# A change to a kernel

A Trainium2 kernel in raw Bass. Each change is traced through the code before it is run; then its result is given, and at the end why.

## The inputs

From the reference program:

~~~python
kernel_name = 'mk_dlrm_tower_d1_rec_r8_13f8ab'
~~~

The reference program's inputs, by name, type and shape:

~~~text
dense_ctx: float32 [2048, 16]
ids: int32 [2048, 27]
tbl_0: float32 [125000, 128]
tbl_1: float32 [1000, 128]
tbl_2: float32 [1250, 128]
tbl_3: float32 [1250, 128]
tbl_4: float32 [12500, 128]
tbl_5: float32 [1000, 128]
tbl_6: float32 [12500, 128]
tbl_7: float32 [1000, 128]
tbl_8: float32 [1000, 128]
tbl_9: float32 [1250, 128]
tbl_10: float32 [1250, 128]
tbl_11: float32 [12500, 128]
tbl_12: float32 [12500, 128]
tbl_13: float32 [1000, 128]
tbl_14: float32 [12500, 128]
tbl_15: float32 [12500, 128]
tbl_16: float32 [1000, 128]
tbl_17: float32 [1250, 128]
tbl_18: float32 [1000, 128]
tbl_19: float32 [1000, 128]
tbl_20: float32 [1000, 128]
tbl_21: float32 [1250, 128]
tbl_22: float32 [1000, 128]
tbl_23: float32 [12500, 128]
tbl_24: float32 [1250, 128]
tbl_25: float32 [1000, 128]
tbl_26: float32 [12500, 128]
W_top1: float32 [367, 512]
b_top1: float32 [512]
W_top2: float32 [512, 256]
b_top2: float32 [256]
W_top3: float32 [256, 1]
~~~

## The kernel

This version passes the check below.

~~~python
from contextlib import ExitStack
import concourse.bass as bass
from concourse import mybir
F32 = mybir.dt.float32
F32R = mybir.dt.float32r
I32 = mybir.dt.int32
ALU = mybir.AluOpType
ACT = mybir.ActivationFunctionType
P = 128
BATCH, NF, D = 2048, 27, 128
DENSE = 16
H1, H2 = 512, 256
ROWS = 1000
ONEHOT = [1, 5, 7, 8, 13, 16]
GATHERED = [f for f in range(NF) if f not in ONEHOT]
FEATURE = GATHERED + ONEHOT
TILES = BATCH // P
PAIRS = TILES // 2
PB = 2 * P
SLOTS = 32
Q = P // SLOTS
GW = (Q - 1) * SLOTS + NF
HALF = NF // 2
NB = HALF + 1
KT = -(-NB // Q)
BANK = 512
GPB = BANK // P
CB = 2
CHUNKS = P // (Q * GPB * CB)
O1, O2 = H1 // P, H2 // P
LAST_R, LAST_T = HALF // KT, HALF % KT
DENSE_P = SLOTS * LAST_R + HALF
NX, NGATH = len(ONEHOT), len(GATHERED)
RT = -(-ROWS // P)
GROUP = 3
GROUPS = [list(range(s, min(s + GROUP, NGATH))) for s in range(0, NGATH, GROUP)]
NG = len(GROUPS)
def ring_order():
    order = []
    for g in range(max(NG, NX)):
        order += [("A", g)] * (g < NG) + [("X", g)] * (g < NX)
    return order + [("B", g) for g in range(NG)]
def k_rows(t):
    return P if t <= LAST_T else SLOTS * LAST_R
RING = ring_order()
SELECTS = 2
EARLY = 1
NR = len(RING)
A_END = NR - NG
assert NGATH % GROUP == 0
assert NR % 2 == 0 and NX % 2 == 0
def build(nc, dense_t, ids, ids_t, low_half, tables, w1, b1, w2, b2, w3, out):
    with ExitStack() as ctx:
        def sb(name, shape, dt=F32):
            return ctx.enter_context(nc.sbuf_tensor(name, shape, dt))
        def psum(name, shape):
            return ctx.enter_context(nc.psum_tensor(name, shape, F32))
        def sem(name):
            return ctx.enter_context(nc.semaphore(name))
        ident = sb("ident", [P, P])
        idx = [sb(f"idx{h}", [P, NF], I32) for h in range(2)]
        e = [sb(f"e{h}", [P, NGATH, D]) for h in range(2)]
        eT = sb("eT", [P, 2, P, SLOTS])
        row_i = sb("row_i", [P, RT], I32)
        row_f = sb("row_f", [P, RT])
        ids_x = sb("ids_x", [P, NX, PB], I32)
        raw = [sb(f"raw{n}", [P, RT, D]) for n in range(2)]
        hi = sb("hi", [P, NX, RT, D], F32R)
        lo = sb("lo", [P, NX, RT, D], F32R)
        oh = [sb(f"oh{n}", [P, RT, PB], F32R) for n in range(2)]
        z = sb("z", [P, 2, KT, PB])
        from_low = sb("from_low", [P, KT], I32)
        w1_sb = sb("w1_sb", [P, KT, H1])
        w2_sb = sb("w2_sb", [P, O1, H2])
        w3_sb = sb("w3_sb", [P, O2])
        b1_sb = sb("b1_sb", [P, O1])
        b2_sb = sb("b2_sb", [P, O2])
        h1 = sb("h1", [P, O1, PB])
        h2 = sb("h2", [P, O2, PB])
        y = sb("y", [1, P + BATCH])
        ring_ps = [psum(f"ring_ps{n}", [P, BANK // P, P]) for n in range(2)]
        gram_ps = [psum(f"gram_ps{n}", [P, CB, BANK]) for n in range(2)]
        mlp_ps = [psum(f"mlp_ps{n}", [P, 2, PB]) for n in range(2)]
        s_w = sem("weights_loaded")
        s_b = sem("biases_loaded")
        s_raw = [sem(f"raw{n}_loaded") for n in range(2)]
        s_split = sem("table_split")
        s_hi = sem("table_high_part")
        s_dense = sem("dense_loaded")
        s_ids = [sem(f"ids{h}_loaded") for h in range(2)]
        s_idx = sem("ids_x_loaded")
        s_gath = [[sem(f"gathered{h}_{g}") for g in range(NG)] for h in range(2)]
        s_go = sem("gather_begun")
        s_zero = sem("pads_zeroed")
        s_id0 = sem("ident_zeroed")
        s_ident = sem("ident_ready")
        s_row = sem("row_numbers")
        s_rowf = sem("row_numbers_float")
        s_oh = sem("onehot_ready")
        s_ring = sem("ring_bank_filled")
        s_ev = sem("ring_bank_evacuated")
        s_gram = sem("gram_chunk_ready")
        s_extv = sem("gram_chunk_extracted_by_vector")
        s_exta = sem("gram_chunk_extracted_by_scalar")
        s_vgo = sem("selection_begun")
        s_mask = sem("mask_loaded")
        s_sel = sem("z_part_selected")
        s_l1 = sem("layer1_bank_ready")
        s_h1 = sem("h1_bank_ready")
        s_l2 = sem("layer2_ready")
        s_h2 = sem("h2_ready")
        s_l3 = sem("layer3_ready")
        s_y = sem("y_ready")
        s_out = sem("out_stored")
        zin = z[:, 1]
        dense_rows = zin[DENSE_P:DENSE_P + DENSE, LAST_T, :]
        def rows_of(k):
            return min(P, ROWS - k * P)
        def place(h):
            return P * (1 - h)
        def extract(copy, quads, c, h):
            n = CHUNKS * h + c
            b0 = place(h) + c * CB * GPB * Q
            samples = z[:, :, :, b0:b0 + CB * GPB * Q].rearrange("p v t (g q) -> p q g v t", q=Q)
            products = gram_ps[n % 2][:, :, :].rearrange("p a (g c) -> p (a g) c", c=P)
            for q in quads:
                own = products[SLOTS * q:SLOTS * q + NF, :, q * NF:(q + 1) * NF]
                for r in range(LAST_R + 1):
                    nt = min(KT, HALF - KT * r)
                    pairs = bass.AP(own.tensor, own.offset + KT * r,
                                    [list(own.ap[0]), list(own.ap[1]), [HALF + 1, 2], [1, nt]])
                    copy(samples[SLOTS * r:SLOTS * r + NF, q, :, :, 0:nt], pairs)
                last = copy(samples[SLOTS * LAST_R:SLOTS * LAST_R + HALF, q, :, 1, LAST_T],
                            products[SLOTS * q:SLOTS * q + HALF, :, q * NF + HALF])
            return last
        block = ctx.enter_context(nc.Block())
        @block.sync
        def _(sp):
            def load_ids(h, tile):
                sp.dma_start(idx[h][:, :], ids[bass.ds(tile * P, P), :]).then_inc(s_ids[h], 16)
            def gathers_done(h, i):
                for g in range(NG):
                    sp.wait_ge(s_gath[h][g], 16 * GROUP * (i + 1))
            def load_ids_x(i):
                sp.dma_start(ids_x[:, :, :], ids_t[:, bass.ds(i * PB, PB)].partition_broadcast(P)).then_inc(s_idx, 16)
            load_ids(0, 0)
            load_ids(1, 1)
            load_ids_x(0)
            sp.dma_start(from_low[:, :], low_half).then_inc(s_mask, 16)
            for u, f in enumerate(ONEHOT):
                if u >= 2:
                    sp.wait_ge(s_split, u - 1)
                full = ROWS // P
                sp.dma_start(raw[u % 2][:, 0:full, :],
                             tables[f][0:full * P, :].rearrange("(k p) d -> p k d", p=P)).then_inc(s_raw[u % 2], 16)
                sp.dma_start(raw[u % 2][0:ROWS - full * P, full, :],
                             tables[f][full * P:ROWS, :]).then_inc(s_raw[u % 2], 16)
            sp.wait_ge(s_zero, 2)
            sp.dma_start(dense_rows[:, P:PB], dense_t[:, 0:P]).then_inc(s_dense, 16)
            with sp.Fori(1, PAIRS) as i:
                gathers_done(0, i - 1)
                load_ids(0, 2 * i)
                sp.wait_ge(s_oh, NX * i)
                load_ids_x(i)
                gathers_done(1, i - 1)
                load_ids(1, 2 * i + 1)
                sp.wait_ge(s_l1, 2 * i)
                sp.dma_start(dense_rows, dense_t[:, bass.ds(i * PB - P, PB)]).then_inc(s_dense, 16)
            sp.wait_ge(s_l1, 2 * PAIRS)
            sp.dma_start(dense_rows[:, 0:P], dense_t[:, BATCH - P:BATCH]).then_inc(s_dense, 16)
            sp.wait_ge(s_y, PAIRS + 1)
            sp.dma_start(out.rearrange("b o -> o b"), y[:, P:P + BATCH]).then_inc(s_out, 16)
            sp.wait_ge(s_out, 16)
        @block.gpsimd
        def _(pool):
            def gather_tile(h, i, first=False):
                pool.wait_ge(s_ids[h], 16 * (i + 1))
                nc.gpsimd.sem_inc(s_go, 1)
                for g, group in enumerate(GROUPS):
                    if not first:
                        pool.wait_ge(s_ring, NR * (i - 1) + RING.index(("AB"[h], g)) + 1)
                        nc.gpsimd.sem_inc(s_go, 1)
                    for s in group:
                        f = FEATURE[s]
                        pool.indirect_dma_start(
                            out=e[h][:, s, :], out_offset=None, in_=tables[f],
                            in_offset=bass.IndirectOffsetOnAxis(ap=idx[h][:, f:f + 1], axis=0),
                        ).then_inc(s_gath[h][g], 16)
            nc.gpsimd.memset(ident[:, :], 0.0).then_inc(s_id0, 1)
            nc.gpsimd.iota(row_i[:, :], pattern=[[P, RT]], base=0, channel_multiplier=1).then_inc(s_row, 1)
            pool.wait_ge(s_id0, 1)
            nc.gpsimd.affine_select(out=ident[:, :], in_=ident[:, :], compare_op=ALU.not_equal, fill=1.0,
                                    base=0, pattern=[[-1, P]], channel_multiplier=1).then_inc(s_ident, 1)
            gather_tile(0, 0, True)
            gather_tile(1, 0, True)
            with pool.Fori(1, PAIRS) as i:
                gather_tile(0, i)
                gather_tile(1, i)
        @block.tensor
        def _(pe):
            def fill(n, i, first):
                kind, g = RING[n]
                if not (first and n < 2):
                    pe.wait_ge(s_ev, NR * i + n - 1)
                if kind == "X":
                    pe.wait_ge(s_oh, NX * i + g + 1)
                    for k in range(RT):
                        rows = rows_of(k)
                        for part in (hi, lo):
                            last = nc.tensor.matmul(
                                ring_ps[n % 2][:, 0:2, :].rearrange("d a b -> d (a b)"),
                                part[0:rows, g, k, :], oh[g % 2][0:rows, k, :],
                                start=(k == 0 and part is hi), stop=(k == RT - 1 and part is lo))
                else:
                    h = "AB".index(kind)
                    pe.wait_ge(s_gath[h][g], 16 * len(GROUPS[g]) * (i + 1))
                    for k, s in enumerate(GROUPS[g]):
                        last = nc.tensor.transpose(ring_ps[n % 2][:, k, :], e[h][:, s, :], ident[:, :])
                last.then_inc(s_ring, 1)
            def gram_tile(h, i, first=False):
                pe.wait_ge(s_ev, NR * i + (A_END if h == 0 else NR))
                for c in range(CHUNKS):
                    n = CHUNKS * h + c
                    if not (first and n < 2):
                        pe.wait_ge(s_extv, 2 * CHUNKS * i + n - 1)
                        pe.wait_ge(s_exta, 2 * CHUNKS * i + n - 1)
                    for k in range(CB * GPB):
                        b = (c * CB * GPB + k) * Q
                        col = (k % GPB) * P
                        slots = eT[:, h, b:b + Q, :].rearrange("d q s -> d (q s)")[:, 0:GW]
                        last = nc.tensor.matmul(gram_ps[n % 2][0:GW, k // GPB, col:col + Q * NF], slots,
                                                eT[:, h, b:b + Q, 0:NF], start=True, stop=True)
                    last.then_inc(s_gram, 1)
            def layer1(m, half, cols):
                for o in range(2 * half, 2 * half + 2):
                    for t in range(KT):
                        last = nc.tensor.matmul(mlp_ps[half][:, o % 2, cols],
                                                w1_sb[0:k_rows(t), t, o * P:(o + 1) * P],
                                                zin[0:k_rows(t), t, cols],
                                                start=(t == 0), stop=(t == KT - 1))
                last.then_inc(s_l1, 1)
            def layer2(m, cols):
                pe.wait_ge(s_h1, 2 * (m + 1))
                for o in range(O2):
                    for k in range(O1):
                        last = nc.tensor.matmul(mlp_ps[0][:, o, cols], w2_sb[:, k, o * P:(o + 1) * P],
                                                h1[:, k, cols], start=(k == 0), stop=(k == O1 - 1))
                last.then_inc(s_l2, 1)
            def layer3(m, cols):
                pe.wait_ge(s_h2, m + 1)
                for k in range(O2):
                    last = nc.tensor.matmul(mlp_ps[1][0:1, 0, cols], w3_sb[:, k:k + 1], h2[:, k, cols],
                                            start=(k == 0), stop=(k == O2 - 1))
                last.then_inc(s_l3, 1)
            def step_b(i, first=False):
                cols = slice(0, PB)
                for g in range(EARLY):
                    fill(A_END + g, i, False)
                pe.wait_ge(s_sel, SELECTS * (2 * i + 1))
                pe.wait_ge(s_dense, 16 * (i + 1))
                if not first:
                    pe.wait_ge(s_h2, i)
                layer1(i, 0, cols)
                if not first:
                    pe.wait_ge(s_y, i)
                layer1(i, 1, cols)
                for g in range(EARLY, NG):
                    fill(A_END + g, i, False)
                layer2(i, cols)
            pe.wait_ge(s_ident, 1)
            for n in range(A_END):
                fill(n, 0, True)
            pe.wait_ge(s_zero, 2)
            gram_tile(0, 0, True)
            pe.wait_ge(s_w, 2 * 16)
            pe.wait_ge(s_b, 3 * 16)
            step_b(0, True)
            with pe.Fori(1, PAIRS) as i:
                gram_tile(1, i - 1)
                for n in range(A_END):
                    fill(n, i, False)
                layer3(i - 1, slice(0, PB))
                gram_tile(0, i)
                step_b(i)
            gram_tile(1, PAIRS - 1)
            layer3(PAIRS - 1, slice(0, PB))
            tail = slice(0, P)
            pe.wait_ge(s_sel, SELECTS * TILES)
            pe.wait_ge(s_dense, 16 * (PAIRS + 1))
            layer1(PAIRS, 0, tail)
            pe.wait_ge(s_y, PAIRS)
            layer1(PAIRS, 1, tail)
            layer2(PAIRS, tail)
            layer3(PAIRS, tail)
        @block.scalar
        def _(act):
            def evacuate(n, i):
                kind, g = RING[n]
                act.wait_ge(s_ring, NR * i + n + 1)
                if kind == "X":
                    nc.scalar.copy(eT[:, :, :, NGATH + g], ring_ps[n % 2][:, 0:2, :]).then_inc(s_ev, 1)
                else:
                    h, s, ns = "AB".index(kind), GROUPS[g][0], len(GROUPS[g])
                    nc.scalar.copy(eT[:, h, :, s:s + ns].rearrange("d b s -> d s b"),
                                   ring_ps[n % 2][:, 0:ns, :]).then_inc(s_ev, 1)
            def extract_tile(h, i):
                for c in range(CHUNKS):
                    act.wait_ge(s_gram, CHUNKS * (2 * i + h) + c + 1)
                    extract(nc.scalar.copy, (2, 3), c, h).then_inc(s_exta, 1)
            def relu1(m, half, cols):
                act.wait_ge(s_l1, 2 * m + half + 1)
                for o in range(2 * half, 2 * half + 2):
                    last = nc.scalar.activation(h1[:, o, cols], mlp_ps[half][:, o % 2, cols], ACT.Relu,
                                                bias=b1_sb[:, o:o + 1])
                last.then_inc(s_h1, 1)
            def relu2(m, cols):
                act.wait_ge(s_l2, m + 1)
                for o in range(O2):
                    last = nc.scalar.activation(h2[:, o, cols], mlp_ps[0][:, o, cols], ACT.Relu,
                                                bias=b2_sb[:, o:o + 1])
                last.then_inc(s_h2, 1)
            def output(m, samples, cols):
                act.wait_ge(s_l3, m + 1)
                nc.scalar.copy(y[:, samples], mlp_ps[1][0:1, 0, cols]).then_inc(s_y, 1)
            def step_b(i):
                cols = slice(0, PB)
                for g in range(EARLY):
                    evacuate(A_END + g, i)
                relu1(i, 0, cols)
                relu1(i, 1, cols)
                for g in range(EARLY, NG):
                    evacuate(A_END + g, i)
                relu2(i, cols)
            act.dma_start(b1_sb[:, :], b1).then_inc(s_b, 16)
            act.dma_start(b2_sb[:, :], b2).then_inc(s_b, 16)
            act.dma_start(w3_sb[:, :], w3).then_inc(s_b, 16)
            act.dma_start(w1_sb[:, :, :], w1).then_inc(s_w, 16)
            act.dma_start(w2_sb[:, :, :], w2.rearrange("(k p) o -> p k o", p=P)).then_inc(s_w, 16)
            for n in range(A_END):
                evacuate(n, 0)
            act.wait_ge(s_zero, 2)
            extract_tile(0, 0)
            act.wait_ge(s_b, 3 * 16)
            step_b(0)
            with act.Fori(1, PAIRS) as i:
                act.wait_ge(s_l1, 2 * i)
                extract_tile(1, i - 1)
                for n in range(A_END):
                    evacuate(n, i)
                output(i - 1, bass.ds((i - 1) * PB, PB), slice(0, PB))
                extract_tile(0, i)
                step_b(i)
            tail = slice(0, P)
            act.wait_ge(s_l1, 2 * PAIRS)
            extract_tile(1, PAIRS - 1)
            output(PAIRS - 1, slice(BATCH - PB, BATCH), slice(0, PB))
            relu1(PAIRS, 0, tail)
            relu1(PAIRS, 1, tail)
            relu2(PAIRS, tail)
            output(PAIRS, slice(BATCH, BATCH + P), tail)
        @block.vector
        def _(dve):
            def onehot(u, i):
                for k in range(RT):
                    last = nc.vector.tensor_scalar(oh[u % 2][0:rows_of(k), k, :], ids_x[0:rows_of(k), u, :],
                                                   row_f[0:rows_of(k), k:k + 1], None, ALU.is_equal)
                last.then_inc(s_oh, 1)
            def onehots(us, i, first=False):
                for u in us:
                    if u >= 2:
                        dve.wait_ge(s_ring, NR * i + RING.index(("X", u - 2)) + 1)
                    elif not first:
                        dve.wait_ge(s_ring, NR * (i - 1) + RING.index(("X", NX + u - 2)) + 1)
                    onehot(u, i)
            def extract_tile(h, i):
                for c in range(CHUNKS):
                    dve.wait_ge(s_gram, CHUNKS * (2 * i + h) + c + 1)
                    extract(nc.vector.tensor_copy, (0, 1), c, h).then_inc(s_extv, 1)
                    if (c + 1) % (CHUNKS // SELECTS) == 0:
                        select(h, i, c)
            def select(h, i, c):
                dve.wait_ge(s_extv, CHUNKS * (2 * i + h) + c + 1)
                dve.wait_ge(s_exta, CHUNKS * (2 * i + h) + c + 1)
                nc.vector.sem_inc(s_vgo, 1)
                nb = P // SELECTS
                b0 = place(h) + (c + 1) * P // CHUNKS - nb
                for rows, nt in ((slice(0, SLOTS * LAST_R), KT), (slice(SLOTS * LAST_R, P), LAST_T)):
                    last = nc.vector.copy_predicated(
                        z[rows, 1, 0:nt, b0:b0 + nb],
                        from_low[rows, 0:nt].rearrange("p (t b) -> p t b", b=1).to_broadcast([rows.stop - rows.start, nt, nb]),
                        z[rows, 0, 0:nt, b0:b0 + nb])
                last.then_inc(s_sel, 1)
            dve.wait_ge(s_row, 1)
            nc.vector.tensor_copy(row_f[:, :], row_i[:, :]).then_inc(s_rowf, 1)
            nc.vector.memset(eT[:, :, :, NF:SLOTS], 0.0).then_inc(s_zero, 1)
            nc.vector.memset(z[:, :, :, :], 0.0).then_inc(s_zero, 1)
            def split(u):
                dve.wait_ge(s_raw[u % 2], 32 * (u // 2 + 1))
                full = ROWS // P
                for n, (rows, tiles) in enumerate([(P, slice(0, full)), (ROWS - full * P, slice(full, RT))]):
                    nc.vector.tensor_copy(hi[0:rows, u, tiles, :], raw[u % 2][0:rows, tiles, :]).then_inc(s_hi, 1)
                for n, (rows, tiles) in enumerate([(P, slice(0, full)), (ROWS - full * P, slice(full, RT))]):
                    dve.wait_ge(s_hi, 2 * u + n + 1)
                    last = nc.vector.tensor_tensor(lo[0:rows, u, tiles, :], raw[u % 2][0:rows, tiles, :],
                                                   hi[0:rows, u, tiles, :].bitcast(F32), ALU.subtract)
                last.then_inc(s_split, 1)
            dve.wait_ge(s_rowf, 1)
            dve.wait_ge(s_idx, 16)
            for u in range(NX):
                split(u)
                onehots([u], 0, True)
            dve.wait_ge(s_zero, 2)
            dve.wait_ge(s_mask, 16)
            extract_tile(0, 0)
            with dve.Fori(1, PAIRS) as i:
                dve.wait_ge(s_idx, 16 * (i + 1))
                onehots(range(2), i)
                dve.wait_ge(s_l1, 2 * i)
                extract_tile(1, i - 1)
                onehots(range(2, NX), i)
                extract_tile(0, i)
            dve.wait_ge(s_l1, 2 * PAIRS)
            extract_tile(1, PAIRS - 1)
def kernel(**inputs):
    import numpy as np
    import concourse.bacc as bacc
    from concourse.bass_utils import run_bass_kernel_spmd
    nc = bacc.Bacc("TRN2", target_bir_lowering=False, num_devices=1)
    arrays = {}
    def dram(name, a):
        a = np.ascontiguousarray(a)
        arrays[name] = a
        return nc.dram_tensor(name, a.shape, mybir.dt.from_np(a.dtype), kind="ExternalInput").ap()
    w = np.asarray(inputs["W_top1"])
    def pair(a, b):
        fi, fj = sorted((FEATURE[a], FEATURE[b]))
        return w[fj * (fj - 1) // 2 + fi]
    w1 = np.zeros((P, KT, H1), w.dtype)
    low_half = np.zeros((P, KT), np.int32)
    for n in range(HALF):
        for i in range(NF):
            p, t = SLOTS * (n // KT) + i, n % KT
            low_half[p, t] = not n <= i <= n + HALF
            if i != n:
                w1[p, t] = pair(i, n if low_half[p, t] else n + HALF + 1)
    for i in range(HALF):
        w1[SLOTS * LAST_R + i, LAST_T] = pair(i, HALF)
    w1[DENSE_P:DENSE_P + DENSE, LAST_T] = w[NF * (NF - 1) // 2:]
    args = [
        dram("dense_t", np.asarray(inputs["dense_ctx"]).T),
        dram("ids", inputs["ids"]),
        dram("ids_t", np.asarray(inputs["ids"])[:, ONEHOT].T),
        dram("low_half", low_half),
        [dram(f"tbl_{f}", inputs[f"tbl_{f}"]) for f in range(NF)],
        dram("w1", w1),
        dram("b1", np.asarray(inputs["b_top1"]).reshape(O1, P).T),
        dram("w2", inputs["W_top2"]),
        dram("b2", np.asarray(inputs["b_top2"]).reshape(O2, P).T),
        dram("w3", np.asarray(inputs["W_top3"]).reshape(O2, P).T),
    ]
    out = nc.dram_tensor("out", (BATCH, 1), F32, kind="ExternalOutput").ap()
    build(nc, *args, out)
    r = run_bass_kernel_spmd(nc, [arrays], core_ids=[0])
    return r.results[0]["out"]
~~~

## The check

Each version is built for the chip and then run in the instruction-level simulator with its race detector on. The run must end, and the outputs must be finite and agree with the reference within bounds. A version can fail by a data race, a semaphore race, a deadlock, NaN or inf, wrong values, a read of memory that it has not written, or a refusal by the build. The simulator fills memory that was never written with NaN and refuses most reads of bytes that still belong to an earlier tile. The race detector takes semaphore waits and drains, with what follows from them, as order. Queue order serves between TensorE's matmuls and transposes, except in the row-tile case below; on another engine it does not order a compute instruction's write after an earlier compute instruction's read, whatever the distance. It also counts as data races, when nothing orders them, two engines on one PSUM bank and 32-partition quadrant, reads included; two matmuls from different row tiles of one tiling mode into one bank and quadrant; and two Pool instructions in which different Q7 cores both read or both write the same 16 partitions, the cores being counted from each operand's start partition. A wait on an engine's compute instruction covers its earlier compute instructions. Most reads of SBUF or PSUM bytes last written under another tensor's name are refused, padding included.

## Change 1, to the kernel above

~~~diff
--- before.py
+++ after.py
@@ -33,8 +33,9 @@
 NX, NGATH = len(ONEHOT), len(GATHERED)
 RT = -(-ROWS // P)
 GROUP = 3
-GROUPS = [list(range(s, min(s + GROUP, NGATH))) for s in range(0, NGATH, GROUP)]
-NG = len(GROUPS)
+NG = NGATH // GROUP
+GROUPS = [list(range(GROUP * g, GROUP * (g + 1) if g < NG - 1 else NGATH)) for g in range(NG)]
+OHB = 3 if NX % 3 == 0 else 4
 def ring_order():
     order = []
     for g in range(max(NG, NX)):
@@ -43,12 +44,11 @@
 def k_rows(t):
     return P if t <= LAST_T else SLOTS * LAST_R
 RING = ring_order()
-SELECTS = 2
-EARLY = 1
+SELECTS = 4
+EARLY = 3
 NR = len(RING)
 A_END = NR - NG
-assert NGATH % GROUP == 0
-assert NR % 2 == 0 and NX % 2 == 0
+assert NR % 2 == 0 and NX % OHB == 0
 def build(nc, dense_t, ids, ids_t, low_half, tables, w1, b1, w2, b2, w3, out):
     with ExitStack() as ctx:
         def sb(name, shape, dt=F32):
@@ -67,7 +67,7 @@
         raw = [sb(f"raw{n}", [P, RT, D]) for n in range(2)]
         hi = sb("hi", [P, NX, RT, D], F32R)
         lo = sb("lo", [P, NX, RT, D], F32R)
-        oh = [sb(f"oh{n}", [P, RT, PB], F32R) for n in range(2)]
+        oh = [sb(f"oh{n}", [P, RT, PB], F32R) for n in range(OHB)]
         z = sb("z", [P, 2, KT, PB])
         from_low = sb("from_low", [P, KT], I32)
         w1_sb = sb("w1_sb", [P, KT, H1])
@@ -90,6 +90,7 @@
         s_ids = [sem(f"ids{h}_loaded") for h in range(2)]
         s_idx = sem("ids_x_loaded")
         s_gath = [[sem(f"gathered{h}_{g}") for g in range(NG)] for h in range(2)]
+        s_used = [sem(f"idx{h}_used") for h in range(2)]
         s_go = sem("gather_begun")
         s_zero = sem("pads_zeroed")
         s_id0 = sem("ident_zeroed")
@@ -133,14 +134,12 @@
                 last = copy(samples[SLOTS * LAST_R:SLOTS * LAST_R + HALF, q, :, 1, LAST_T],
                             products[SLOTS * q:SLOTS * q + HALF, :, q * NF + HALF])
             return last
+        print("SBUF left", nc.sbuf_bytes_remaining)
         block = ctx.enter_context(nc.Block())
         @block.sync
         def _(sp):
             def load_ids(h, tile):
                 sp.dma_start(idx[h][:, :], ids[bass.ds(tile * P, P), :]).then_inc(s_ids[h], 16)
-            def gathers_done(h, i):
-                for g in range(NG):
-                    sp.wait_ge(s_gath[h][g], 16 * GROUP * (i + 1))
             def load_ids_x(i):
                 sp.dma_start(ids_x[:, :, :], ids_t[:, bass.ds(i * PB, PB)].partition_broadcast(P)).then_inc(s_idx, 16)
             load_ids(0, 0)
@@ -158,11 +157,11 @@
             sp.wait_ge(s_zero, 2)
             sp.dma_start(dense_rows[:, P:PB], dense_t[:, 0:P]).then_inc(s_dense, 16)
             with sp.Fori(1, PAIRS) as i:
-                gathers_done(0, i - 1)
+                sp.wait_ge(s_used[0], i)
                 load_ids(0, 2 * i)
                 sp.wait_ge(s_oh, NX * i)
                 load_ids_x(i)
-                gathers_done(1, i - 1)
+                sp.wait_ge(s_used[1], i)
                 load_ids(1, 2 * i + 1)
                 sp.wait_ge(s_l1, 2 * i)
                 sp.dma_start(dense_rows, dense_t[:, bass.ds(i * PB - P, PB)]).then_inc(s_dense, 16)
@@ -185,6 +184,7 @@
                         pool.indirect_dma_start(
                             out=e[h][:, s, :], out_offset=None, in_=tables[f],
                             in_offset=bass.IndirectOffsetOnAxis(ap=idx[h][:, f:f + 1], axis=0),
+                            engine_sem=s_used[h] if s == NGATH - 1 else None,
                         ).then_inc(s_gath[h][g], 16)
             nc.gpsimd.memset(ident[:, :], 0.0).then_inc(s_id0, 1)
             nc.gpsimd.iota(row_i[:, :], pattern=[[P, RT]], base=0, channel_multiplier=1).then_inc(s_row, 1)
@@ -209,7 +209,7 @@
                         for part in (hi, lo):
                             last = nc.tensor.matmul(
                                 ring_ps[n % 2][:, 0:2, :].rearrange("d a b -> d (a b)"),
-                                part[0:rows, g, k, :], oh[g % 2][0:rows, k, :],
+                                part[0:rows, g, k, :], oh[g % OHB][0:rows, k, :],
                                 start=(k == 0 and part is hi), stop=(k == RT - 1 and part is lo))
                 else:
                     h = "AB".index(kind)
@@ -307,30 +307,12 @@
                 for c in range(CHUNKS):
                     act.wait_ge(s_gram, CHUNKS * (2 * i + h) + c + 1)
                     extract(nc.scalar.copy, (2, 3), c, h).then_inc(s_exta, 1)
-            def relu1(m, half, cols):
-                act.wait_ge(s_l1, 2 * m + half + 1)
-                for o in range(2 * half, 2 * half + 2):
-                    last = nc.scalar.activation(h1[:, o, cols], mlp_ps[half][:, o % 2, cols], ACT.Relu,
-                                                bias=b1_sb[:, o:o + 1])
-                last.then_inc(s_h1, 1)
-            def relu2(m, cols):
-                act.wait_ge(s_l2, m + 1)
-                for o in range(O2):
-                    last = nc.scalar.activation(h2[:, o, cols], mlp_ps[0][:, o, cols], ACT.Relu,
-                                                bias=b2_sb[:, o:o + 1])
-                last.then_inc(s_h2, 1)
             def output(m, samples, cols):
                 act.wait_ge(s_l3, m + 1)
                 nc.scalar.copy(y[:, samples], mlp_ps[1][0:1, 0, cols]).then_inc(s_y, 1)
-            def step_b(i):
-                cols = slice(0, PB)
-                for g in range(EARLY):
-                    evacuate(A_END + g, i)
-                relu1(i, 0, cols)
-                relu1(i, 1, cols)
-                for g in range(EARLY, NG):
-                    evacuate(A_END + g, i)
-                relu2(i, cols)
+            def evacuate_b(i):
+                for n in range(A_END, NR):
+                    evacuate(n, i)
             act.dma_start(b1_sb[:, :], b1).then_inc(s_b, 16)
             act.dma_start(b2_sb[:, :], b2).then_inc(s_b, 16)
             act.dma_start(w3_sb[:, :], w3).then_inc(s_b, 16)
@@ -340,8 +322,7 @@
                 evacuate(n, 0)
             act.wait_ge(s_zero, 2)
             extract_tile(0, 0)
-            act.wait_ge(s_b, 3 * 16)
-            step_b(0)
+            evacuate_b(0)
             with act.Fori(1, PAIRS) as i:
                 act.wait_ge(s_l1, 2 * i)
                 extract_tile(1, i - 1)
@@ -349,29 +330,38 @@
                     evacuate(n, i)
                 output(i - 1, bass.ds((i - 1) * PB, PB), slice(0, PB))
                 extract_tile(0, i)
-                step_b(i)
+                evacuate_b(i)
             tail = slice(0, P)
             act.wait_ge(s_l1, 2 * PAIRS)
             extract_tile(1, PAIRS - 1)
             output(PAIRS - 1, slice(BATCH - PB, BATCH), slice(0, PB))
-            relu1(PAIRS, 0, tail)
-            relu1(PAIRS, 1, tail)
-            relu2(PAIRS, tail)
             output(PAIRS, slice(BATCH, BATCH + P), tail)
         @block.vector
         def _(dve):
             def onehot(u, i):
                 for k in range(RT):
-                    last = nc.vector.tensor_scalar(oh[u % 2][0:rows_of(k), k, :], ids_x[0:rows_of(k), u, :],
+                    last = nc.vector.tensor_scalar(oh[u % OHB][0:rows_of(k), k, :], ids_x[0:rows_of(k), u, :],
                                                    row_f[0:rows_of(k), k:k + 1], None, ALU.is_equal)
                 last.then_inc(s_oh, 1)
             def onehots(us, i, first=False):
                 for u in us:
-                    if u >= 2:
-                        dve.wait_ge(s_ring, NR * i + RING.index(("X", u - 2)) + 1)
+                    if u >= OHB:
+                        dve.wait_ge(s_ring, NR * i + RING.index(("X", u - OHB)) + 1)
                     elif not first:
-                        dve.wait_ge(s_ring, NR * (i - 1) + RING.index(("X", NX + u - 2)) + 1)
+                        dve.wait_ge(s_ring, NR * (i - 1) + RING.index(("X", NX + u - OHB)) + 1)
                     onehot(u, i)
+            def relu(out, ps, bias):
+                return nc.vector.tensor_scalar(out, ps, bias, 0.0, ALU.add, ALU.max)
+            def relu1(m, half, cols):
+                dve.wait_ge(s_l1, 2 * m + half + 1)
+                for o in range(2 * half, 2 * half + 2):
+                    last = relu(h1[:, o, cols], mlp_ps[half][:, o % 2, cols], b1_sb[:, o:o + 1])
+                last.then_inc(s_h1, 1)
+            def relu2(m, cols):
+                dve.wait_ge(s_l2, m + 1)
+                for o in range(O2):
+                    last = relu(h2[:, o, cols], mlp_ps[0][:, o, cols], b2_sb[:, o:o + 1])
+                last.then_inc(s_h2, 1)
             def extract_tile(h, i):
                 for c in range(CHUNKS):
                     dve.wait_ge(s_gram, CHUNKS * (2 * i + h) + c + 1)
@@ -412,15 +402,27 @@
             dve.wait_ge(s_zero, 2)
             dve.wait_ge(s_mask, 16)
             extract_tile(0, 0)
+            dve.wait_ge(s_b, 3 * 16)
+            relu1(0, 0, slice(0, PB))
+            relu1(0, 1, slice(0, PB))
             with dve.Fori(1, PAIRS) as i:
                 dve.wait_ge(s_idx, 16 * (i + 1))
                 onehots(range(2), i)
+                relu2(i - 1, slice(0, PB))
+                onehots(range(2, OHB), i)
                 dve.wait_ge(s_l1, 2 * i)
                 extract_tile(1, i - 1)
-                onehots(range(2, NX), i)
+                onehots(range(OHB, NX), i)
                 extract_tile(0, i)
+                relu1(i, 0, slice(0, PB))
+                relu1(i, 1, slice(0, PB))
+            relu2(PAIRS - 1, slice(0, PB))
+            tail = slice(0, P)
             dve.wait_ge(s_l1, 2 * PAIRS)
             extract_tile(1, PAIRS - 1)
+            relu1(PAIRS, 0, tail)
+            relu1(PAIRS, 1, tail)
+            relu2(PAIRS, tail)
 def kernel(**inputs):
     import numpy as np
     import concourse.bacc as bacc
~~~

### Trace

**Step 1. Inventory of the diff, in order.**
- Constants: NG = 21 // 3 = 7, and GROUPS is rewritten. OHB = 3, SELECTS 2→4, EARLY 1→3. The assert becomes NX % OHB.
- `oh`: three buffers instead of two.
- `s_used[h]`: two new semaphores. A `print` of `nc.sbuf_bytes_remaining` is added.
- SP: `gathers_done` (seven waits on `s_gath`) goes; waits on `s_used[0]` and `s_used[1]` replace it.
- Pool: `engine_sem=s_used[h]` on the last gather of a tile.
- PE: `oh[g % OHB]`.
- ACT: `relu1`, `relu2` and `wait_ge(s_b)` go; `evacuate_b` stays.
- DVE: `onehot` reuse distance becomes 3; it gains `relu`, `relu1`, `relu2` and a wait on `s_b`, at new places in the prologue, loop and tail.

**Step 2. Constants.** GROUPS are [0..2] … [18..20], seven groups of three, as before. RING is A0 X0 A1 X1 … A5 X5 A6 (13 entries), then B0..B6, so NR = 20 and A_END = 13. 20 % 2 = 0 and 6 % 3 = 0, so the assert holds. CHUNKS = 4.

**Step 3. Space.** One `oh` is 8·256·4 = 8192 bytes per partition. The large tensors come to about 178,500 bytes with three of them, against roughly 208 KiB usable. PSUM is unchanged at 2 + 4 + 2 = 8 banks. There is room.

**Step 4. One-hot buffers.** Does DVE overwrite a buffer PE still reads? In the first trip u = 0,1,2 write fresh buffers. u = 3 reuses oh[0] and waits for `RING.index(("X", 0)) + 1` = 2. At trip i, u = 0 reuses the buffer last read by X3 and waits for 20(i−1)+8; u = 1 waits on X4; u = 2 waits on X5, which is 20(i−1)+12. PE reads `oh[g % OHB]` after `s_oh` 6i+g+1. `then_inc(s_ring, 1)` sits on the last matmul, so it covers the earlier ones. Closed by the `NX + u - OHB` wait.

**Step 5. `ids_x`.** All six onehots still finish before `sp.wait_ge(s_oh, NX * i)`, and DVE waits for `s_idx` 16(i+1) before reading the new contents.

**Step 6. Index tiles.** `s == NGATH - 1` is s = 20, the last gather in program order, so each `gather_tile` raises `s_used[h]` once. At i = 1, SP waits for 1 (tile 0's gathers processed by Pool) and rewrites idx[0]; at i = 7 it waits for 7. Is that enough while gather data may still be in flight? The Trainium skill's DMA page puts SWDGE descriptor computation on the GpSimd cores, which is where the offsets are consumed; a wait on the last Pool instruction covers the earlier ones. The exact meaning of `engine_sem` is not printed; its name and use fit an engine-side completion. A small risk remains.

**Step 7. What else did the removed waits protect?** For `s_gath`, the next increments to (h, g) follow `pool.wait_ge(s_ring, NR*(i-1)+...)`. PE raised that only after waiting for 48·i on the same semaphore, so counts cannot mix. For `s_ids[h]`, the reload follows Pool's wait on the former value. The `e` tile rewrite is guarded by the same ring wait. Nothing is left open.

**Step 8. Four selects.** (c+1) % 1 = 0 on every chunk, nb = 32, and b0 = place(h)+32(c+1)−32 = place(h)+32c. `samples` for chunk c is the same 32 columns. The select waits for both `s_extv` and `s_exta` at 4(2i+h)+c+1, covering its own writes and ACT's. ACT may meanwhile write chunk c+1, which is other columns. PE waits for 4(2i+1): at i = 0 that is 4, tile (0,0) complete; at the end 64 = 16 tiles · 4. On the next reuse of z, both extractors wait for `s_l1` 2i, after PE waited for those selects. No overlap.

**Step 9. Operands of the new relu.** `tensor_scalar(out, ps, bias, 0.0, add, max)` has one PSUM fp32 input, a [P,1] SBUF fp32 scalar, an immediate and fp32 SBUF output. One PSUM tensor input is allowed on VectorE. It computes max(x+b, 0), which equals Relu. The biases are loaded under `s_b`, and DVE waits for 48, the total of all three DMAs, before the first relu. ACT no longer reads them, and PE keeps its own `s_b` wait for w3.

**Step 10. MLP banks.** The Trainium skill's PSUM page makes simultaneous access by two engines to one bank and quadrant an error, so each handover counts.
- mlp_ps[0]: layer1(i,0) waits for `s_h2` i (DVE read out layer 2); relu1 waits for `s_l1` 2i+1; layer2 waits for `s_h1` 2(i+1); relu2 waits for `s_l2` i+1.
- mlp_ps[1]: layer1(i,1) waits for `s_y` i, ACT's output; relu1(i,1) waits for 2i+2; layer3 waits for `s_h2` i+1, later than relu1 on DVE; output waits for `s_l3`.

ACT and DVE meet on mlp_ps[1] only through PE's waits. All handovers are ordered.

**Step 11. h1 and h2.** relu1(i) overwrites h1, last read by layer2(i−1). Its `s_l1` increment comes from a later PE matmul, and TensorE completes matmuls in program order. relu2(i) overwrites h2 after `s_l2` i+1, which follows layer3(i−1). Ordered.

**Step 12. Deadlock, first trips.** PE: fills 0..12, gram(0,0), B0..B2, layer1(0), B3..B6, layer2(0). DVE: splits, onehots, extract(0,0), relu1(0,0), relu1(0,1). B2 (n = 15) needs `s_ev` 14, which ACT supplies right after extract(0,0). layer2 needs `s_h1` 2, supplied. DVE trip 1: onehots 0 and 1, relu2(0) on `s_l2` 1, onehot 2, extract(1,0). PE trip 1 starts with gram(1,0), whose first chunks need extractions already made and whose later ones need DVE to pass relu2(0); layer2(0) was issued before, so it does. Could onehot 3 block? It needs X0 of trip 1, filled after gram(1,0), and extract(1,0) precedes it on DVE. layer3(0) needs `s_h2` 1, already given; gram(0,1) then feeds extract(0,1).

**Step 13. Middle and last.** At trip 4, layer1(4,0) needs `s_h2` 4 from relu2(3), early in DVE's trip 4, and dense 80, which SP sends after `s_l1` 8. In the tail, DVE does relu2(7) on `s_l2` 8, extract(1,7), relu1(8,·) on 17 and 18, relu2(8) on 9. PE asks for `s_sel` 64, `s_dense` 144, `s_y` 8, `s_h1` 18 and `s_h2` 9. ACT's output(8) makes `s_y` 9, which is SP's PAIRS+1. Counts match.

**Step 14. eT with ACT's new order.** `evacuate_b` starts once extract(0,i) is done. B evacuations of trip i follow `s_ring` of fills that PE issues after gram(1,i−1), the last reader of that half. gram(0,i) reads half 0, which B does not write. X evacuations write both halves, also after gram(1,i−1). No gap.

**Step 15. Weighing.** No fault was found. The riskiest new access is the early reload of `idx[h]`, ordered by `sp.wait_ge(s_used[h], i)` against the engine-side completion of the last gather. Next is DVE's reading of the MLP banks, closed by PE's waits on `s_h1` and `s_h2`. The remaining doubt is the unprinted behaviour of `engine_sem` and of the `sbuf_bytes_remaining` attribute. The version is expected to pass.

Verdict before the run: it passes the check (chance of passing: 83 in 100).

### Result

The version failed with a data race.

~~~text
RaceCondition: Single-core race (core 0)
WRITE(idx0) without proper synchronization with prior op READ(idx0) that updates gathered0_0 to 16, but this WRITE only waited on gathered0_0 >= 0. The current op is SDMA packets on HWDGE queue of SP (qSPDynamicHW) engines 0,1,2,3,4,5,6,7,8,9,10,11,12,13,14,15 (#17 on engine 0).
Prior Instruction I-132 :  PL DMACopy out=[dt.float32@e0_set:[[2688, 128], [1, 128]]] in=[dt.float32@tbl_0_set:[[128, 125000], [1, 128]], dt.int32@idx0_set:[[27, 128], [1, 1]], R[Pool_last_index_130]] queue=qPoolDynamic mode=Copy oob_is_err=True cce_op=AluOpType.bypass single_packet=False ant_dge_precooked=False  update:S[gathered0_0]+=16
Current Instruction I-88 :  SP DMACopy out=[dt.int32@idx0_set:[[27, 128], [1, 27]], R64[SP_bcreg0_lo:SP_bcreg0_hi]] in=[dt.int32@ids_set:R[SP_tmp_86][[27, 128], [1, 27]], R64[SP_bcreg0_lo:SP_bcreg0_hi]] queue=qSPDynamicHW mode=Copy oob_is_err=True cce_op=AluOpType.bypass single_packet=False ant_dge_precooked=True  update:S[ids0_loaded]+=16
~~~

## Trying a fix

The message sets SP's load_ids write of idx0 against the first gather, from tbl_0 into e0, which reads idx0 and raises gathered0_0 to 16; the write waited for gathered0_0 >= 0 only. At i = 1 SP waits for s_used[0] >= 1, raised through engine_sem on the gather with s == 20. That orders no earlier gather's index read, which counts as finished at that gather's own DMA completion. The change set this off by replacing gathers_done(0, i - 1) with sp.wait_ge(s_used[0], i). SP must again wait for every group before the reload: 3 gathers of 16, so 48·i on each s_gath[0][g]. idx1 has the same slip with s_used[1]. More engine_sem marks would rest on unprinted behaviour, so the completion waits return and s_used goes.

~~~diff
--- before.py
+++ after.py
@@ -91,5 +91,4 @@
         s_idx = sem("ids_x_loaded")
         s_gath = [[sem(f"gathered{h}_{g}") for g in range(NG)] for h in range(2)]
-        s_used = [sem(f"idx{h}_used") for h in range(2)]
         s_go = sem("gather_begun")
         s_zero = sem("pads_zeroed")
@@ -141,4 +140,7 @@
             def load_ids(h, tile):
                 sp.dma_start(idx[h][:, :], ids[bass.ds(tile * P, P), :]).then_inc(s_ids[h], 16)
+            def gathers_done(h, i):
+                for g in range(NG):
+                    sp.wait_ge(s_gath[h][g], 16 * len(GROUPS[g]) * (i + 1))
             def load_ids_x(i):
                 sp.dma_start(ids_x[:, :, :], ids_t[:, bass.ds(i * PB, PB)].partition_broadcast(P)).then_inc(s_idx, 16)
@@ -158,9 +160,9 @@
             sp.dma_start(dense_rows[:, P:PB], dense_t[:, 0:P]).then_inc(s_dense, 16)
             with sp.Fori(1, PAIRS) as i:
-                sp.wait_ge(s_used[0], i)
+                gathers_done(0, i - 1)
                 load_ids(0, 2 * i)
                 sp.wait_ge(s_oh, NX * i)
                 load_ids_x(i)
-                sp.wait_ge(s_used[1], i)
+                gathers_done(1, i - 1)
                 load_ids(1, 2 * i + 1)
                 sp.wait_ge(s_l1, 2 * i)
@@ -185,5 +187,4 @@
                             out=e[h][:, s, :], out_offset=None, in_=tables[f],
                             in_offset=bass.IndirectOffsetOnAxis(ap=idx[h][:, f:f + 1], axis=0),
-                            engine_sem=s_used[h] if s == NGATH - 1 else None,
                         ).then_inc(s_gath[h][g], 16)
             nc.gpsimd.memset(ident[:, :], 0.0).then_inc(s_id0, 1)
~~~

Each reload now follows the full completion of all 21 gathers that read that index tile. The next gathers into a group wait for s_ids, raised after SP's wait, so counts cannot mix. Gathers of pair i−1 need only ring fills of pair i−2, so SP cannot deadlock. The remaining risk is a fault the first one hid, in the moved relus, the four selects or the three one-hot buffers; their handovers recount cleanly. Chance of passing: 91 in 100.

The patched version passed the check.

The run confirms that completion waits before both reloads close the race; on a chip the patched version was not run. They cure the fault and give up the early reload of `idx[h]`, while the rest of the change stays. "SP must again wait" is too strong, as PE raises `s_ring` only after its own waits on `s_gath`, and waits of SP on `s_ring` could give the same order. "need only ring fills of pair i−2" is false: `gather_tile` also waits for `s_ids[h]`, whose loads SP issued earlier.

## Why change 1 failed

The rule comes from the message: the checker books a gather's read of its index tile to the DMA, and counts it as finished at that gather's own completion increment. In the passing kernel `gathers_done` supplied this order, with 48·i on each of seven semaphores per half, which is all 21 gathers.

Chip harm is unclear and not run. The Trainium skill's DMA page has Q7 cores build the descriptors, and gives the full completion count as the order an author has between DMAs.

The trace in hindsight. Step 6 went wrong. It asked the right question about `idx[h]`, then closed it with "a wait on the last Pool instruction covers the earlier ones". That rule was applied to DMAs, which finish under their own semaphores. It also took `engine_sem` from "its name and use" as a signal that releases the index reads of all 21 gathers.

The printed code showed the weakness: the removed waits were on the very semaphores that the gathers raise on completion, while the replacement came from one gather per tile.

Step 7 closed with "Nothing is left open". That leaned on step 6 for the main duty of the removed waits, the read of `idx[h]` before the reload, and so was false. Step 1 has a harmless slip: `evacuate_b` does not stay, it is new and takes the place of ACT's `step_b`. Step 15 named this access as the riskiest but repeated the same closure. The patched version passed with the relus, selects and one-hot buffers that steps 4, 8 and 10 cleared.

To carry over. When a change replaces waits on the completion semaphores of indirect DMAs with an engine-side signal before their index tile is rewritten, treat the index read as open until each gather's own completion count, unless a stated rule says the signal releases it. In this run the checker did not let a signal on the last gather alone cover the first gather.
